# A change to a kernel

A Trainium2 kernel in Tile. Each change is traced through the code before it is run; then its result is given, and at the end why.

## The inputs

The reference program's inputs, by name, type and shape:

~~~text
x: float32 [1, 256, 256, 128]
L0_conv_ln_scale: float32 [128]
L0_conv_ln_bias: float32 [128]
L0_conv_Wq: float32 [128, 128]
L0_conv_Wk: float32 [128, 128]
L0_conv_Wv: float32 [128, 128]
L0_conv_Wb: float32 [128, 4]
L0_conv_Wg: float32 [128, 128]
L0_conv_Wo: float32 [128, 128]
L1_conv_Wf: float32 [128, 128]
L1_conv_bf: float32 [128]
L1_conv_Wi: float32 [128, 128]
L1_conv_bi: float32 [128]
L1_conv_Wd: float32 [128, 128]
L1_conv_bd: float32 [128]
L1_conv_A_real: float32 [64, 7, 7]
L1_conv_A_imag: float32 [64, 7, 7]
L1_conv_B_real: float32 [64, 7, 7]
L1_conv_B_imag: float32 [64, 7, 7]
L2_conv_ln_in_w: float32 [128]
L2_conv_ln_in_b: float32 [128]
L2_conv_p_in_w: float32 [256, 128]
L2_conv_g_in_w: float32 [256, 128]
L2_conv_ln_out_w: float32 [128]
L2_conv_ln_out_b: float32 [128]
L2_conv_p_out_w: float32 [128, 128]
L2_conv_g_out_w: float32 [128, 128]
L3_conv_kernel: float32 [3, 3, 128, 128]
L3_conv_bias: float32 [128]
L3_conv_W: float32 [128, 128]
~~~

## The kernel

This version passes the check below. Parts that the changes do not touch are left out, as marked.

~~~python
import math
from contextlib import ExitStack
import numpy as np
import concourse.bass as bass
from concourse import mybir
from concourse._compat import with_exitstack
F32 = mybir.dt.float32
AF = mybir.ActivationFunctionType
ALU = mybir.AluOpType
AX = mybir.AxisListType
PSUM = bass.MemoryType.PSUM
DRAM = bass.MemoryType.DRAM
NOSYNC = mybir.DependencyInfo(mybir.DependencyClass.NoSync, mybir.DependencyReason.DATA)
P = 128
N = 256
NPIX = N * N
NCH = NPIX // 512
NH, HD = 4, 32
KS = 7
HC = P // 2
LN_EPS = 1e-5
LN_EXP = "natural_log_exp_and_others"
EXP_TANH = "exp_and_others"
SIGMOID = "sigmoid_and_others"
class Kernel:
    def __init__(self, tc, ins, out):
        self.tc, self.nc, self.out = tc, tc.nc, out
        self.i = ins
        self.last = {}
    def chain(self, key, ins):
        prev = self.last.get(key)
        if prev is not None:
            self.tc.add_manual_dep(ins.ins, prev, NOSYNC, reason=key)
        self.last[key] = ins.ins.name
        return ins
    def act(self, out, in_, func, bias=0.0, scale=1.0, **kw):
        return self.nc.scalar.activation(out, in_, func, bias=bias, scale=scale, **kw)
    def table(self, name, key="table"):
        return self.chain(key, self.nc.scalar.preload_act_table_set(name))
    def mm(self, out, lhsT, rhs, start=True, stop=True):
        return self.nc.tensor.matmul(out, lhsT, rhs, start=start, stop=stop)
    def column(self, pool, src, name):
        t = pool.tile([src.shape[0], 1], F32, name=name)
        self.nc.sync.dma_start(t, src.rearrange("(c o) -> c o", o=1))
        return t
    def load(self, pool, src, name):
        t = pool.tile(list(src.shape), F32, name=name)
        self.nc.sync.dma_start(t, src)
        return t
    def group_affine(self, pool, psum, stats, group, tag, whole=False):
        nc = self.nc
        mv = pool.tile([P, 2], F32, name=f"mv{tag}")
        nc.vector.bn_aggr(mv, stats)
        pm = psum.tile([P, 2], F32, name=f"pm{tag}", tag="gn")
        self.mm(pm[:, 0:1], group, mv[:, 0:1])
        mg = pool.tile([P, 1], F32, name=f"mg{tag}")
        nc.vector.tensor_copy(mg, pm[:, 0:1])
        d = pool.tile([P, 1], F32, name=f"gd{tag}")
        nc.vector.tensor_sub(d, mv[:, 0:1], mg)
        v = pool.tile([P, 1], F32, name=f"gv{tag}")
        nc.vector.scalar_tensor_tensor(v, d, d, mv[:, 1:2], ALU.mult, ALU.add)
        pv = psum.tile([P, 2], F32, name=f"pv{tag}", tag="gn")
        self.mm(pv[:, 0:1], group, v)
        sd = pool.tile([P, 1], F32, name=f"sd{tag}")
        self.chain("table", self.act(sd, pv[:, 0:1], AF.Sqrt, bias=self.eps))
        ab = pool.tile([P, 2], F32, name=f"ab{tag}")
        nc.vector.reciprocal(ab[:, 0:1], sd)
        nc.vector.scalar_tensor_tensor(ab[:, 1:2], mg, -1.0, ab[:, 0:1], ALU.mult, ALU.mult)
        if whole:
            return ab, mg, sd
        return ab
    def centering(self, pool, psum, ab, tag):
        lc = pool.tile([P, P], F32, name=f"lc{tag}")
        self.nc.vector.tensor_scalar_mul(lc, self.cmat, ab[:, 0:1])
        pc = psum.tile([P, 2], F32, name=f"pc{tag}", tag="gn")
        self.mm(pc[:, 0:1], self.cmat, ab[:, 1:2])
        cb = pool.tile([P, 1], F32, name=f"cb{tag}")
        self.nc.vector.tensor_copy(cb, pc[:, 0:1])
        return lc, cb
    def layer_norm(self, out, src, lc, cb, work, psum, key):
        nc = self.nc
        n = src.shape[-1]
        zc = psum.tile([P, n], F32, name="zc", tag="zc")
        self.mm(zc, lc, src)
        sq = work.tile([P, n], F32, name="sq", tag="sq")
        self.act(sq, zc, AF.Square, bias=cb)
        var = psum.tile([P, n], F32, name="var", tag="var")
        self.mm(var, self.omat, sq)
        rs = work.tile([P, n], F32, name="rs", tag="rs")
        self.chain(key, self.act(rs, var, AF.Ln, bias=self.eps))
        self.chain(key, self.act(rs, rs, AF.Exp, scale=-0.5))
        nc.vector.scalar_tensor_tensor(out, zc, cb, rs, ALU.add, ALU.mult)
    def constants(self, pool):
        nc = self.nc
        self.ident = self.load(pool, self.i["c_ident"], "ident")
        self.cmat = self.load(pool, self.i["c_center"], "cmat")
        self.omat = self.load(pool, self.i["c_mean"], "omat")
        self.g4 = self.load(pool, self.i["c_group4"], "g4")
        self.eps = pool.tile([P, 1], F32, name="eps")
        nc.vector.memset(self.eps, LN_EPS)
        self.eps8 = pool.tile([P, 1], F32, name="eps8")
        nc.vector.memset(self.eps8, 1e-8)
        self.zero = pool.tile([P, 1], F32, name="zero")
        nc.vector.memset(self.zero, 0.0)
        self.one = pool.tile([P, 1], F32, name="one")
        nc.vector.memset(self.one, 1.0)
    def transpose_in(self, xT, stats):
        nc, tc = self.nc, self.tc
        x = self.i["x"].rearrange("b h w c -> (b h w) c")
        with ExitStack() as c:
            io = c.enter_context(tc.tile_pool(name="p0", bufs=3))
            ps = c.enter_context(tc.tile_pool(name="p0s", bufs=3, space=PSUM))
            for b in range(NPIX // 1024):
                xin = io.tile([P, 8, P], F32, name="xin")
                nc.sync.dma_start(xin, x[b * 1024:(b + 1) * 1024].rearrange("(p t) c -> p t c", t=8))
                xo = io.tile([P, P, 8], F32, name="xo")
                pt = ps.tile([P, 8, P], F32, name="pt")
                for t in range(8):
                    nc.tensor.transpose(pt[:, t, :], xin[:, t, :], self.ident)
                for h in range(2):
                    o, i = xo[:, :, 4 * h:4 * h + 4], pt[:, 4 * h:4 * h + 4, :].rearrange("c t p -> c p t")
                    if h:
                        nc.scalar.copy(o, i)
                    else:
                        nc.vector.tensor_copy(o, i)
                xf = xo.rearrange("c p t -> c (p t)")
                for h in range(2):
                    nc.vector.bn_stats(stats[:, 2 * b + h, :], xf[:, h * 512:(h + 1) * 512])
                nc.gpsimd.dma_start(xT[:, b * 1024:(b + 1) * 1024], xf)
    def attention(self, xT, x1T, znT, biasD, stats0, stats1):
        nc, tc, I = self.nc, self.tc, self.i
        with ExitStack() as c:
            wp = c.enter_context(tc.tile_pool(name="aw", bufs=1))
            with ExitStack() as c1:
                ps0 = c1.enter_context(tc.tile_pool(name="awp", bufs=2, space=PSUM))
                ab = self.group_affine(wp, ps0, stats0, self.g4, "0")
                lc, cb = self.centering(wp, ps0, ab, "0")
                lns = self.column(wp, I["L0_conv_ln_scale"], "lns")
                lnb = self.column(wp, I["L0_conv_ln_bias"], "lnb")
                w, wb, raws = {}, {}, {}
                self.lnb = lnb
                for nm, f in (("q", -1.0 / math.sqrt(HD)), ("k", 1.0), ("v", 1.0), ("g", 1.0), ("b", -1.0)):
                    raw = raws[nm] = self.load(wp, I["L0_conv_W" + nm], "raw" + nm)
                    m = raw.shape[1]
                    pb = ps0.tile([P, 2], F32, name="pb" + nm, tag="gn")
                    self.mm(pb[:m, 0:1], raw, lnb)
                    wb[nm] = wp.tile([m, 1], F32, name="wb" + nm)
                    nc.vector.tensor_scalar_mul(wb[nm], pb[:m, 0:1], 0.5 if nm == "g" else f)
                    w[nm] = wp.tile([P, m], F32, name="w" + nm)
                    nc.vector.tensor_scalar(w[nm], raw, lns, f, ALU.mult, ALU.mult)
                wb["gn"] = wp.tile([P, 1], F32, name="wbgn")
                nc.vector.tensor_scalar_mul(wb["gn"], wb["g"], -2.0)
                vbl = wp.tile([P, P], F32, name="vbl")
                nc.vector.tensor_copy(vbl, lnb.to_broadcast([P, P]))
                pvb = ps0.tile([P, P], F32, name="pvb")
                self.mm(pvb, vbl, raws["v"])
                vb = wp.tile([P, P], F32, name="vb")
                nc.vector.tensor_copy(vb, pvb)
                wo = {"f": self.load(wp, I["L0_conv_Wo"], "wo"), "h": wp.tile([P, P], F32, name="woh")}
                nc.vector.tensor_scalar_mul(wo["h"], wo["f"], 0.5)
            with ExitStack() as c1:
                io = c1.enter_context(tc.tile_pool(name="a1", bufs=3))
                work = c1.enter_context(tc.tile_pool(name="a1w", bufs=3))
                ps = c1.enter_context(tc.tile_pool(name="a1s", bufs=2, space=PSUM))
                self.table(LN_EXP)
                for b in range(NPIX // 1024):
                    xin = io.tile([P, 1024], F32, name="xin")
                    nc.sync.dma_start(xin, xT[:, b * 1024:(b + 1) * 1024])
                    zn = io.tile([P, 1024], F32, name="zn")
                    bi = io.tile([NH, 1024], F32, name="bi")
                    for h in range(2):
                        s = slice(h * 512, (h + 1) * 512)
                        self.layer_norm(zn[:, s], xin[:, s], lc, cb, work, ps, "table")
                        pb = ps.tile([NH, 512], F32, name="pbias")
                        self.mm(pb, w["b"], zn[:, s])
                        nc.vector.tensor_scalar_add(bi[:, s], pb, wb["b"])
                    nc.gpsimd.dma_start(znT[:, b * 1024:(b + 1) * 1024], zn)
                    nc.gpsimd.dma_start(biasD[:, b * 1024:(b + 1) * 1024], bi)
            flag = self.bounded(wp, raws, w, wb)
            self.last = {}
            with tc.If(flag > 0) as small:
                self.attend_bounded(xT, x1T, znT, biasD, w, wb, vb, wo, stats1)
            self.last = {}
            with small.Else():
                self.attend_any(xT, x1T, znT, biasD, w, wb, wo, stats1)
            self.last = {}
    def bounded(self, wp, raws, w, wb):
        nc, tc = self.nc, self.tc
        V = nc.vector
        with ExitStack() as c:
            sp = c.enter_context(tc.tile_pool(name="bd", bufs=1))
            ps = c.enter_context(tc.tile_pool(name="bdp", bufs=1, space=PSUM))
            m32 = self.load(sp, self.i["c_block32"], "m32")
            wide = sp.tile([P, P], F32, name="wide")
            V.tensor_copy(wide.rearrange("c (h d) -> c h d", h=NH), w["b"].unsqueeze(2).to_broadcast([P, NH, HD]))
            bcol = {}
            sums = sp.tile([P, 8], F32, name="sums")
            junk = sp.tile([P, P], F32, name="junk")
            gram = {}
            for nm, t in (("q", w["q"]), ("k", w["k"]), ("g", w["g"]), ("b", wide)):
                pg = ps.tile([P, P], F32, name="gram" + nm)
                self.mm(pg, t, t)
                gram[nm] = sp.tile([P, P], F32, name="gr" + nm)
                V.tensor_copy(gram[nm], pg)
            V.tensor_tensor(junk, gram["q"], gram["k"], ALU.mult)
            V.tensor_tensor(junk, junk, m32, ALU.mult)
            V.tensor_reduce(sums[:, 0:1], junk, AX.X, ALU.add)
            for n, nm in ((1, "q"), (2, "k"), (5, "g"), (6, "b")):
                j2 = sp.tile([P, P], F32, name="j" + nm)
                V.tensor_tensor(j2, gram[nm], self.ident, ALU.mult)
                V.tensor_reduce(sums[:, n:n + 1], j2, AX.X, ALU.add)
            V.tensor_tensor(sums[:, 3:4], wb["q"], wb["q"], ALU.mult)
            V.tensor_tensor(sums[:, 4:5], wb["k"], wb["k"], ALU.mult)
            pb = ps.tile([P, 2], F32, name="pbw")
            rawb = sp.tile([P, P], F32, name="rawb")
            V.tensor_copy(rawb.rearrange("c (h d) -> c h d", h=NH), raws["b"].unsqueeze(2).to_broadcast([P, NH, HD]))
            self.mm(pb[:, 0:1], rawb, self.lnb)
            cst = sp.tile([P, 2], F32, name="cst")
            V.tensor_copy(cst[:, 0:1], pb[:, 0:1])
            V.tensor_copy(cst[:, 1:2], wb["g"])
            c2 = sp.tile([P, 2], F32, name="c2")
            V.tensor_tensor(c2, cst, cst, ALU.mult)
            ph = ps.tile([P, 5], F32, name="phs")
            self.mm(ph, m32, sums[:, 0:5])
            hs = sp.tile([P, 5], F32, name="hs5")
            V.tensor_copy(hs, ph)
            t = sp.tile([P, 8], F32, name="terms")
            V.tensor_scalar_mul(t[:, 0:1], hs[:, 0:1], float(P * P))
            V.tensor_tensor(t[:, 1:2], hs[:, 1:2], hs[:, 4:5], ALU.mult)
            V.tensor_tensor(t[:, 2:3], hs[:, 2:3], hs[:, 3:4], ALU.mult)
            V.tensor_scalar_mul(t[:, 1:3], t[:, 1:3], float(P))
            V.tensor_tensor(t[:, 3:4], hs[:, 3:4], hs[:, 4:5], ALU.mult)
            V.tensor_scalar_mul(t[:, 4:6], sums[:, 5:7], float(P))
            V.tensor_copy(t[:, 6:8], c2)
            self.chain("table", self.act(t, t, AF.Sqrt))
            tot = sp.tile([P, 1], F32, name="tot")
            V.tensor_reduce(tot, t, AX.X, ALU.add)
            pt = ps.tile([1, P], F32, name="ptot")
            nc.tensor.transpose(pt, tot, self.ident)
            top = sp.tile([1, 2], F32, name="top")
            V.tensor_reduce(top[:, 0:1], pt, AX.X, ALU.max)
            V.tensor_scalar(top[:, 1:2], top[:, 0:1], 30.0, 0.0, ALU.is_lt, ALU.add)
            fl = wp.tile([1, 1], mybir.dt.int32, name="flag")
            V.tensor_copy(fl, top[:, 1:2])
            return nc.values_load(fl[0:1, 0:1])
    def attend_bounded(self, xT, x1T, znT, biasD, w, wb, vb, wo, stats1):
        nc, tc = self.nc, self.tc
        V = nc.vector
        with ExitStack() as c:
            cp = c.enter_context(tc.tile_pool(name="f0", bufs=1))
            tab = nc.scalar.preload_act_table_set(LN_EXP)
            def act(*a, **k):
                ins = self.act(*a, **k)
                tc.add_manual_dep(ins.ins, tab.ins.name, NOSYNC, reason="table")
                return ins
            ones = cp.tile([P, HD], F32, name="ones")
            V.memset(ones, 1.0)
            bT = cp.tile([P, NH, 2, N], F32, name="bT")
            with ExitStack() as c1:
                bp = c1.enter_context(tc.tile_pool(name="f1", bufs=1))
                ps = c1.enter_context(tc.tile_pool(name="f1s", bufs=2, space=PSUM))
                bias = bp.tile([P, 2, NH, N], F32, name="bias")
                for jc in range(2):
                    nc.sync.dma_start(bias[:, jc], biasD.rearrange("h (j k) -> j h k", k=N)[jc * P:(jc + 1) * P])
                for h in range(NH):
                    pt = ps.tile([P, 2, 2, P], F32, name="pbt")
# ... lines 267 to 270 left out
            io = c.enter_context(tc.tile_pool(name="f2", bufs=2))
            pj = c.enter_context(tc.tile_pool(name="f3", bufs=3))
            hp = c.enter_context(tc.tile_pool(name="f4", bufs=2))
            ps = c.enter_context(tc.tile_pool(name="f5", bufs=2, space=PSUM))
# ... lines 275 to 278 left out
            def chunk(rp):
                m = rp // 2
                if m not in loaded:
                    cols = slice(m * 1024, m * 1024 + 1024)
                    zn = io.tile([P, 1024], F32, name="zn2")
                    nc.sync.dma_start(zn, znT[:, cols])
                    xr = io.tile([P, 1024], F32, name="xr", bufs=3)
                    nc.sync.dma_start(xr, xT[:, cols])
                    loaded[m] = zn, xr
                s = slice((rp % 2) * 512, (rp % 2) * 512 + 512)
                return tuple(x[:, s] for x in loaded[m])
            def project(rp, nm):
# ... lines 291 to 293 left out
                o = pj.tile([P, 4, P] if nm == "v" else [P, 512], F32, name="t" + nm)
                if nm == "v":
                    pv = ps.tile([P, 4, P], F32, name="ppv", tag="pj")
# ... lines 297 to 299 left out
                else:
                    pp = ps.tile([P, 512], F32, name="pp" + nm, tag="pj")
# ... lines 302 to 307 left out
            def score(i):
                if i >= N:
                    return
                q, k, r = t[i // 2, "q"], t[i // 2, "k"], i % 2
                sc = [ps.tile([P, 2, 2, N], F32, name="sc", tag="sc") for _ in range(2)]
                for kc in range(2):
                    for h in range(NH):
                        hs = slice(h * HD, (h + 1) * HD)
                        mm(sc[h // 2][:, h % 2, kc, :], k[hs, r * N + kc * P:r * N + (kc + 1) * P],
                                q[hs, r * N:(r + 1) * N])
                for p2 in range(2):
                    e[i, p2] = sc[p2]
            def exponent(i, p2):
                if i >= N:
                    return
                x = hp.tile([P, 2, 2, N], F32, name="e", bufs=7)
                tt(x, e[i, p2], bT[:, 2 * p2:2 * p2 + 2], ALU.add)
                act_t(x, x, AF.Exp, scale=-1.0)
                e[i, p2] = x
            def values(i):
                v, r = t[i // 2, "v"], i % 2
                nd[i] = ps.tile([P, 2, N], F32, name="nd", tag="nd")
# ... lines 330 to 335 left out
                d = dn[i] = hp.tile([P, N], F32, name="dn")
# ... lines 337 to 339 left out
            def divide(i):
                if i < 0:
                    return
                if i % 2 == 0:
                    og[i // 2] = pj.tile([P, 512], F32, name="og")
                rows = slice((i % 2) * N, (i % 2 + 1) * N)
                tt(og[i // 2][:, rows], nd[i][:, 0, :], dn[i], ALU.mult)
            def output(rp):
# ... lines 348 to 350 left out
                if rp % 2 == 0:
                    x1s[rp // 2] = io.tile([P, 1024], F32, name="x1")
                x1 = x1s[rp // 2]
                s = slice((rp % 2) * 512, (rp % 2) * 512 + 512)
                px = ps.tile([P, 512], F32, name="px", tag="pj")
# ... lines 356 to 380 left out
    def attend_any(self, xT, x1T, znT, biasD, w, wb, wo, stats1):
        nc, tc = self.nc, self.tc
        with ExitStack() as c:
            cp = c.enter_context(tc.tile_pool(name="g0", bufs=1))
            bias = cp.tile([P, 2, NH, N], F32, name="bias")
            for jc in range(2):
                nc.sync.dma_start(bias[:, jc], biasD.rearrange("h (j k) -> j h k", k=N)[jc * P:(jc + 1) * P])
            io = c.enter_context(tc.tile_pool(name="a2", bufs=2))
            pj = c.enter_context(tc.tile_pool(name="a2w", bufs=2))
            hp = c.enter_context(tc.tile_pool(name="a2h", bufs=4))
            ps = c.enter_context(tc.tile_pool(name="a2s", bufs=2, space=PSUM))
            with tc.For_i(0, N // 2) as rp:
                zn = io.tile([P, 512], F32, name="zn2")
                nc.sync.dma_start(zn, znT[:, bass.ds(rp * 512, 512)])
                xr = io.tile([P, 512], F32, name="xr")
                nc.sync.dma_start(xr, xT[:, bass.ds(rp * 512, 512)])
                x1 = io.tile([P, 512], F32, name="x1")
                self.attend(rp, zn, xr, x1, w, wb, wo["h"], bias, pj, hp, ps, stats1)
                nc.sync.dma_start(x1T[:, bass.ds(rp * 512, 512)], x1)
    def attend(self, rp, zn, xr, x1, w, wb, wo, bias, pj, hp, ps, stats1):
        nc = self.nc
        z = zn
        proj = {}
        for nm in ("q", "k", "g"):
            pp = ps.tile([P, 512], F32, name="pp" + nm, tag="pj")
            self.mm(pp, w[nm], z)
            t = pj.tile([P, 512], F32, name="t" + nm)
            if nm == "q":
                self.act(t, pp, AF.Identity, bias=wb["q"])
            elif nm == "k":
                nc.vector.tensor_scalar_add(t, pp, wb["k"])
            else:
                self.act(t, pp, AF.Tanh, bias=wb["g"], scale=0.5)
                nc.vector.tensor_scalar_add(t, t, 1.0)
            proj[nm] = t
        pv = ps.tile([P, 4, P], F32, name="ppv", tag="pj")
        for ch in range(4):
            self.mm(pv[:, ch, :], z[:, ch * P:(ch + 1) * P], w["v"])
        v = pj.tile([P, 4, P], F32, name="tv")
        nc.scalar.copy(v, pv)
        q, k = proj["q"], proj["k"]
        po = ps.tile([P, 2, N], F32, name="po", tag="po", bufs=1)
        for r in range(2):
            for h in range(NH):
                hs = slice(h * HD, (h + 1) * HD)
                sc = ps.tile([P, 2, N], F32, name="sc", tag="sc", bufs=3)
                for jc in range(2):
                    c0 = r * N + jc * P
                    self.mm(sc[:, jc, :], q[hs, c0:c0 + P], k[hs, r * N:(r + 1) * N])
                st = hp.tile([P, 2, N], F32, name="st")
                nc.vector.tensor_tensor(st, sc, bias[:, :, h, :], ALU.add)
                nm = hp.tile([P, 2], F32, name="nm")
                nc.vector.tensor_reduce(nm, st, AX.X, ALU.min)
                su = hp.tile([P, 2], F32, name="su")
                for jc in range(2):
                    self.act(st[:, jc, :], st[:, jc, :], AF.Exp, bias=nm[:, jc:jc + 1], scale=-1.0,
                             accum_out=su[:, jc:jc + 1])
                nc.vector.reciprocal(su, su)
                dg = hp.tile([P, 2, P], F32, name="dg")
                for jc in range(2):
                    nc.vector.tensor_scalar_mul(dg[:, jc, :], self.ident, su[:, jc:jc + 1])
                pe = ps.tile([P, 2, N], F32, name="pe", tag="pe")
# ... lines 443 to 445 left out
                at = hp.tile([P, 2, N], F32, name="at")
                if h % 2:
                    nc.scalar.copy(at, pe)
                else:
                    nc.vector.tensor_copy(at, pe)
                for kc in range(2):
                    self.mm(po[hs, r, :], v[:, 2 * r + kc, hs], at[:, kc, :], start=kc == 0, stop=kc == 1)
        og = pj.tile([P, 512], F32, name="og")
        nc.vector.scalar_tensor_tensor(og, po.rearrange("c r j -> c (r j)"), wb["v"], proj["g"], ALU.add, ALU.mult)
        px = ps.tile([P, 512], F32, name="px", tag="pj")
        self.mm(px, wo, og)
        nc.vector.tensor_tensor(x1, px, xr, ALU.add)
        nc.vector.bn_stats(stats1[:, bass.ds(rp, 1), :].rearrange("p a b -> p (a b)"), x1)
    def spectra(self, HD_, name):
        nc, tc, I = self.nc, self.tc, self.i
        with ExitStack() as c:
            sp = c.enter_context(tc.tile_pool(name=name, bufs=1))
            ps = c.enter_context(tc.tile_pool(name=name + "s", bufs=2, space=PSUM))
            tu = self.load(sp, I["c_rows"], "tu")
            H = sp.tile([46, N, HC], F32, name="H")
            for n, (re, im) in enumerate((("A_real", "A_imag"), ("B_real", "B_imag"))):
                kr, ki = (I["L1_conv_" + x].rearrange("c p q -> p c q") for x in (re, im))
                ka = sp.tile([3 * KS, HC, 2 * KS], F32, name=f"ka{n}")
                nc.vector.memset(ka, 0.0)
                for p0, q0, src in ((0, 0, kr), (0, KS, ki), (KS, 0, ki), (2 * KS, KS, kr)):
                    nc.sync.dma_start(ka[p0:p0 + KS, :, q0:q0 + KS], src)
                o = 32 * n
                for c0 in range(0, HC, 4):
                    ph = ps.tile([P, 4, N], F32, name="ph", tag=f"ph{n}")
                    for cc in range(4):
                        self.mm(ph[o:o + 2 * KS, cc, :], ka[:, c0 + cc, :], tu)
                    dst = H[o:o + 2 * KS, :, c0:c0 + 4].rearrange("q u c -> q c u")
                    if n:
                        nc.scalar.copy(dst, ph[o:o + 2 * KS])
                    else:
                        nc.vector.tensor_copy(dst, ph[o:o + 2 * KS])
                nc.sync.dma_start(HD_[n], H[o:o + 2 * KS])
    def recurrence(self, x1T, x2T, HD_, stats1, stats2):
        nc, tc, I = self.nc, self.tc, self.i
        V = nc.vector
        MUL, ADD, SUB, MAX = ALU.mult, ALU.add, ALU.subtract, ALU.max
        NB = N // 4
        with ExitStack() as c:
            wp = c.enter_context(tc.tile_pool(name="rw", bufs=1))
            ev = wp.tile([P, 2 * N], F32, name="ev")
            for o in range(0, P, 32):
                nc.sync.dma_start(ev[o:o + 2 * KS], I["c_cols"])
            negid = wp.tile([P, P], F32, name="negid")
            V.tensor_scalar_mul(negid, self.ident, -1.0)
            l95 = wp.tile([P, 1], F32, name="l95")
            V.memset(l95, math.log(0.95))
            gw, gb = {}, {}
            with tc.tile_pool(name="rwp", bufs=2, space=PSUM) as ps0:
                ab = self.group_affine(wp, ps0, stats1, self.g4, "1")
                abc = wp.tile([P, 2, 2], F32, name="abc")
                for half in range(2):
                    for ri in range(2):
                        nc.sync.dma_start(abc[half * HC:(half + 1) * HC, ri, :], ab[ri * HC:(ri + 1) * HC, :])
                for g, add in (("f", 2.0), ("i", 0.0), ("d", 0.0)):
                    raw = self.load(wp, I["L1_conv_W" + g], "rw" + g)
                    bv = I["L1_conv_b" + g].rearrange("(r c) -> c r", c=HC)
                    b0 = wp.tile([P, 2], F32, name="rb" + g)
                    pb = ps0.tile([P, 2], F32, name="rpb" + g, tag="gn")
                    for half in range(2):
                        hs = slice(half * HC, (half + 1) * HC)
                        with nc.allow_non_contiguous_dma("a bias vector"):
                            nc.sync.dma_start(b0[hs, :], bv)
                        for ri in range(2):
                            self.mm(pb[hs, ri:ri + 1], raw[:, ri * HC:(ri + 1) * HC], ab[:, 1:2])
                    gb[g] = wp.tile([P, 2], F32, name="gb" + g)
                    V.scalar_tensor_tensor(gb[g], b0, add, pb, ADD, ADD)
                    gw[g] = wp.tile([P, P], F32, name="gw" + g)
                    V.tensor_scalar_mul(gw[g], raw, ab[:, 0:1])
                gbn = wp.tile([P, 2], F32, name="gbn")
                V.tensor_scalar_mul(gbn, gb["d"], -1.0)
            io = c.enter_context(tc.tile_pool(name="r1", bufs=2))
            tp = c.enter_context(tc.tile_pool(name="r1t", bufs=2))
            ps = c.enter_context(tc.tile_pool(name="r1s", bufs=2, space=PSUM))
            wide = lambda n, bufs=None: tp.tile([P, 2, 512], F32, name=n, bufs=bufs)
            thin = lambda n, bufs=None: tp.tile([P, 512], F32, name=n, tag=n.rstrip("0123456789"), bufs=bufs)
            both = lambda t: t.unsqueeze(1).to_broadcast([P, 2, 512])
            ch = lambda ins: self.chain("table", ins)
            D = [{} for _ in range(NB)]
            def tt(out, a, b_, op):
                V.tensor_tensor(out, a, b_, op)
                return out
            def stt(out, a, s, b_, op0, op1):
                V.scalar_tensor_tensor(out, a, s, b_, op0, op1)
                return out
            def square(name, a):
                t = thin(name, 3)
                self.act(t, a, AF.Square)
                return t
            def total(pairs, name, n=1):
                z = ps.tile([P, n, 512], F32, name=name, tag="y" if n == 2 else "s", bufs=1 if n == 2 else 2)
                for i, terms in enumerate(pairs):
                    for k, (m, t) in enumerate(terms):
                        self.mm(z[:, i], m, t, start=k == 0, stop=k == len(terms) - 1)
                return z
            def load(b):
                d = D[b]
                xf = d["xf"] = io.tile([P, 1024], F32, name="xf", bufs=3)
                nc.sync.dma_start(xf, x1T[:, b * 1024:(b + 1) * 1024])
                xc = d["xc"] = io.tile([P, 2, 512], F32, name="xc")
                for half in range(2):
                    src = x1T[:, b * 1024 + half * 512:b * 1024 + (half + 1) * 512]
                    nc.sync.dma_start(xc[half * HC:(half + 1) * HC], src.rearrange("(r c) n -> c r n", c=HC))
                hs = d["hs"] = io.tile([P, 2, HC], F32, name="hs")
                for n in range(2):
                    for r in range(2):
                        o = 64 * n + 32 * r
                        nc.sync.dma_start(hs[o:o + 2 * KS], HD_[n, :, b * 4 + r:b * 4 + 4:2, :])
            def gate(b, g):
                z = ps.tile([P, 2, 512], F32, name="z" + g, tag="z")
                for ri in range(2):
                    for half in range(2):
                        self.mm(z[half * HC:(half + 1) * HC, ri, :], gw[g][:, ri * HC:(ri + 1) * HC],
                                D[b]["xf"][:, half * 512:(half + 1) * 512])
                return z
            def spectrum(b, n, name):
                z = ps.tile([P, 2, 2, N], F32, name=name, tag="z")
                for r in range(2):
                    o = slice(64 * n + 32 * r, 64 * n + 32 * r + 2 * KS)
                    self.mm(z[:, r].rearrange("p i v -> p (i v)"), D[b]["hs"][o].rearrange("q h c -> q (h c)"), ev[o])
                return z
# ... lines 571 to 591 left out
            def gates(b):
# ... lines 593 to 601 left out
                A = d["A"] = wide("A")
# ... lines 603 to 628 left out
            def powers(b):
                d = D[b]
                tr, dn, u = d["t"], d["d"], d["t"]
                for n in (2, 4, 8, 16):
                    t2 = square(f"tq{n}", tr)
                    tr = stt(thin(f"tr{n}", 4), dn, -2.0, t2, MUL, ADD)
                    if n < 16:
                        dn = square(f"dn{n}", dn)
                        u = tt(thin(f"u{n}", 3), u, tr, MUL)
                w2 = tt(thin("w2"), u, d["t"], MUL)
                d["w2"] = tt(w2, w2, tr, SUB)
                d["g"] = stt(thin("g"), w2, 0.5, u, MUL, SUB)
            def product(b):
                d = D[b]
                p = [tt(wide(f"y{i}", 1), d["A"], both(d["v"][:, i]), MUL) for i in range(2)]
                d["av"] = total([[(self.ident, p[0][:, 0]), (negid, p[1][:, 1])],
                                 [(self.ident, p[0][:, 1]), (self.ident, p[1][:, 0])]], "av", 2)
            def inverse(b):
                d = D[b]
                ch(self.act(d["D"], d["D"], AF.Ln))
                ch(self.act(d["D"], d["D"], AF.Exp, scale=-1.0))
            def output(b):
# ... lines 651 to 657 left out
                po = ps.tile([P, 2, 512], F32, name="po", tag="y", bufs=1)
# ... lines 659 to 666 left out
                x2 = io.tile([P, 1024], F32, name="x2")
# ... lines 668 to 688 left out
    def triangle(self, x2T, x3T, leftD, rightD, gateD, prodD, stats2, stats3):
        nc, tc, I = self.nc, self.tc, self.i
        with ExitStack() as c:
            wp = c.enter_context(tc.tile_pool(name="tw", bufs=1))
            w, wb = {}, {}
            with tc.tile_pool(name="twp", bufs=2, space=PSUM) as ps0:
# ... lines 695 to 702 left out
                for nm, m, c0, sc, bb, f in (("pl", "p", 0, lnw, lnb, 1.0), ("pr", "p", P, lnw, lnb, 1.0),
# ... lines 704 to 706 left out
                    pb = ps0.tile([P, 2], F32, name="tpb" + nm, tag="gn")
                    self.mm(pb[:, 0:1], rw, bb)
                    wb[nm] = wp.tile([P, 1], F32, name="twb" + nm)
                    nc.vector.tensor_scalar_mul(wb[nm], pb[:, 0:1], f)
                    w[nm] = wp.tile([P, P], F32, name="tw" + nm)
                    nc.vector.tensor_scalar_mul(w[nm], rw, sc)
            with ExitStack() as c1:
                io = c1.enter_context(tc.tile_pool(name="t1", bufs=2))
                work = c1.enter_context(tc.tile_pool(name="t1w", bufs=3))
                ps = c1.enter_context(tc.tile_pool(name="t1s", bufs=2, space=PSUM))
                for b in range(NPIX // 1024):
                    cols = slice(b * 1024, (b + 1) * 1024)
                    xin = io.tile([P, 1024], F32, name="xin")
                    nc.sync.dma_start(xin, x2T[:, cols])
                    zn = work.tile([P, 1024], F32, name="zn")
                    outs = {nm: io.tile([P, 1024], F32, name="t" + nm) for nm in ("l", "r", "e")}
# ... lines 723 to 727 left out
                    for h in range(2):
                        s = slice(h * 512, (h + 1) * 512)
                        for nm in ("l", "r"):
                            pg = ps.tile([P, 512], F32, name="pg", tag="pg")
                            self.mm(pg, w["g" + nm], zn[:, s])
                            sg = work.tile([P, 512], F32, name="sg")
                            self.chain("table", self.act(sg, pg, AF.Tanh, bias=wb["g" + nm], scale=0.5))
                            nc.vector.tensor_scalar(sg, sg, 0.5, 0.5, ALU.mult, ALU.add)
                            pp = ps.tile([P, 512], F32, name="pp", tag="pp")
                            self.mm(pp, w["p" + nm], zn[:, s])
                            nc.vector.scalar_tensor_tensor(outs[nm][:, s], pp, wb["p" + nm], sg, ALU.add, ALU.mult)
                        pg = ps.tile([P, 512], F32, name="pge", tag="pg")
# ... lines 740 to 743 left out
            with ExitStack() as c1:
                io = c1.enter_context(tc.tile_pool(name="t2", bufs=3))
                ps = c1.enter_context(tc.tile_pool(name="t2s", bufs=2, space=PSUM))
                for d in range(P):
                    lr = io.tile([P, 2, 2, N], F32, name="lr")
                    rk = []
                    for n, src in enumerate((leftD, rightD)):
                        nc.sync.dma_start(lr[:, n], src[d].rearrange("(p a k) -> p a k", p=P, a=2))
                        pt = ps.tile([P, 2, 2, P], F32, name=f"pt{n}", tag=f"pt{n}")
# ... lines 753 to 755 left out
                        t = io.tile([P, 2, 2, P] if n == 0 else [P, 2, P, 2], F32, name=f"k{n}")
# ... lines 757 to 762 left out
                    po = ps.tile([P, 2, N], F32, name="po")
# ... lines 764 to 767 left out
                    o = io.tile([P, 2, N], F32, name="o")
                    self.act(o, po, AF.Copy, scale=1.0 / N)
                    nc.gpsimd.dma_start(prodD[d].rearrange("(p a j) -> p a j", p=P, a=2), o)
            with ExitStack() as c1:
                io = c1.enter_context(tc.tile_pool(name="t3", bufs=3))
                work = c1.enter_context(tc.tile_pool(name="t3w", bufs=3))
                ps = c1.enter_context(tc.tile_pool(name="t3s", bufs=2, space=PSUM))
                self.table(LN_EXP)
                for b in range(NPIX // 1024):
                    cols = slice(b * 1024, (b + 1) * 1024)
                    pr, ga, xin = (io.tile([P, 1024], F32, name=n) for n in ("pr", "ga", "xin"))
# ... lines 779 to 781 left out
                    x3 = io.tile([P, 1024], F32, name="x3")
                    for h in range(2):
                        s = slice(h * 512, (h + 1) * 512)
                        on = work.tile([P, 512], F32, name="on")
                        self.layer_norm(on, pr[:, s], self.cmat, self.zero, work, ps, "table")
                        py = ps.tile([P, 512], F32, name="py")
                        self.mm(py, w["o"], on)
                        y = work.tile([P, 512], F32, name="y")
# ... lines 790 to 794 left out
    def convolution(self, x3T, stats3):
        nc, tc, I = self.nc, self.tc, self.i
        V, G = nc.vector, nc.gpsimd
        MUL, ADD, SUB = ALU.mult, ALU.add, ALU.subtract
        out = self.out.rearrange("b h (p t) c -> (b h) p (t c)", t=2)
        ROWS, W = 16, N + 2
        with ExitStack() as c:
            wp = c.enter_context(tc.tile_pool(name="cw", bufs=1))
            U = wp.tile([P, 6, 3, P], F32, name="U")
            bw = wp.tile([P, 1], F32, name="bw")
            with ExitStack() as c0:
                ps0 = c0.enter_context(tc.tile_pool(name="cwp", bufs=2, space=PSUM))
                wt = c0.enter_context(tc.tile_pool(name="cwt", bufs=1))
# ... lines 808 to 810 left out
                kw = wt.tile([P, 3, 3, P], F32, name="kw")
                for t in range(9):
                    pk = ps0.tile([P, P], F32, name="cpk")
# ... lines 814 to 816 left out
                h = wt.tile([P, 3, P], F32, name="h")
                e = wt.tile([P, 3, P], F32, name="e")
# ... lines 819 to 832 left out
                pb = ps0.tile([P, 2], F32, name="cpb", tag="gn")
                self.mm(pb[:, 0:1], wd, bv)
                V.tensor_tensor(bw, pb[:, 0:1], mg, ADD)
                dg = wt.tile([P, P], F32, name="dg3")
# ... lines 837 to 839 left out
            io = c.enter_context(tc.tile_pool(name="c1", bufs=2))
            tp = c.enter_context(tc.tile_pool(name="c2", bufs=1))
            yp = c.enter_context(tc.tile_pool(name="c3", bufs=2))
            pm = c.enter_context(tc.tile_pool(name="c1m", bufs=1, space=PSUM))
            ps = c.enter_context(tc.tile_pool(name="c1s", bufs=2, space=PSUM))
            NB = N // ROWS
            xps, vs, tmp, late = {}, {}, {}, []
            def normalise(blk):
# ... lines 848 to 851 left out
                xr = io.tile([P, ROWS + 2, N], F32, name="xr", bufs=1)
                xp = xps[blk] = io.tile([P, ROWS + 4, W], F32, name="xp")
# ... lines 854 to 864 left out
            def transform(blk, part):
# ... lines 866 to 870 left out
                T = lambda n: tp.tile([P, 4, W], F32, name=n)
                if part == 0:
                    v = vs[blk] = io.tile([P, 6, 4, W], F32, name="v")
# ... lines 874 to 890 left out
            def store(row, y):
                pt = ps.tile([P, 2, 2, P], F32, name="pt")
                yt = y.rearrange("c (g p t) -> c g t p", g=2, t=2)
                for g in range(2):
                    for t in range(2):
                        nc.tensor.transpose(pt[:, g, t, :], yt[:, g, t, :], self.ident)
                o = yp.tile([P, 2, 2 * P], F32, name="o", bufs=4)
                nc.scalar.copy(o, pt.rearrange("p g t c -> p g (t c)"))
                nc.sync.dma_start(out[row:row + 5:4].rearrange("g p c -> p g c"), o)
            def products(blk, half):
                v, m = vs[blk], {}
                for i in (1, 2, 3, 4, 0, 5):
                    m[i] = pm.tile([P, 2, N], F32, name=f"m{i}")
                    for dx in range(3):
                        self.mm(m[i], U[:, i, dx, :], v[:, i, 2 * half:2 * half + 2, dx:dx + N],
                                start=dx == 0, stop=dx == 2)
                    if late:
                        store(*late.pop(0))
                return {i: t.rearrange("c g w -> c (g w)") for i, t in m.items()}
            def rows(blk, half, m):
                Y = lambda n: yp.tile([P, 512], F32, name=n)
                m2, m4, p_, q_, r_, s_ = (Y(n) for n in ("m2s", "m4s", "p", "q", "r", "s"))
                nc.scalar.copy(m2, m[2])
                V.scalar_tensor_tensor(p_, m[1], bw, m2, ADD, ADD)
                V.scalar_tensor_tensor(q_, m[1], bw, m2, ADD, SUB)
                nc.scalar.copy(m4, m[4])
                V.tensor_tensor(r_, m[3], m4, ADD)
                V.tensor_tensor(s_, m[3], m4, SUB)
# ... lines 919 to 925 left out
                for k in (1, 2, 0, 3):
                    late.append((blk * ROWS + 8 * half + k, y[k]))
            normalise(0)
            normalise(1)
            transform(0, 0)
            transform(0, 1)
            for blk in range(NB):
                for half in range(2):
                    m = products(blk, half)
# ... lines 935 to 939 left out
    def run(self, ctx):
        nc, tc = self.nc, self.tc
        const = ctx.enter_context(tc.tile_pool(name="const", bufs=1))
        dram = ctx.enter_context(tc.tile_pool(name="dram", bufs=1, space=DRAM))
        image = lambda n: dram.tile([P, NPIX], F32, name=n)
        self.constants(const)
        stats = {n: const.tile([P, NCH, 6], F32, name="stats" + n) for n in "0123"}
        xT, x1T, x2T, x3T, znT = (image(n) for n in ("xT", "x1T", "x2T", "x3T", "znT"))
        biasD = dram.tile([NH, NPIX], F32, name="biasD")
        HD_ = dram.tile([2, 2 * KS, N, HC], F32, name="HD")
        leftD, rightD, gateD, prodD = (image(n) for n in ("leftD", "rightD", "gateD", "prodD"))
        self.transpose_in(xT, stats["0"])
        self.spectra(HD_, "sp")
        self.attention(xT, x1T, znT, biasD, stats["0"], stats["1"])
        self.recurrence(x1T, x2T, HD_, stats["1"], stats["2"])
        self.triangle(x2T, x3T, leftD, rightD, gateD, prodD, stats["2"], stats["3"])
        self.convolution(x3T, stats["3"])
@with_exitstack
def tile_kernel(ctx: ExitStack, tc, ins, out):
    Kernel(tc, ins, out).run(ctx)
def constants():
    f = np.float32
    eye = np.eye(P)
    c = np.arange(P)
    g4 = (c[:, None] // 4 == c[None, :] // 4) / 4.0
    ang = 2 * np.pi * ((np.arange(KS)[:, None] + (N - KS) // 2) * np.arange(N)[None, :] % N) / N
    co, si = np.cos(ang), np.sin(ang)
    rows = np.concatenate([co, si, -si], 0)
    cols = np.concatenate([np.concatenate([co, -si], 1), np.concatenate([si, co], 1)], 0)
    a = {"c_ident": eye, "c_center": eye - 1.0 / P, "c_mean": np.full((P, P), 1.0 / P), "c_group4": g4,
         "c_rows": rows, "c_cols": cols,
         "c_block32": c[:, None] // HD == c[None, :] // HD}
    return {k: np.ascontiguousarray(v.astype(f)) for k, v in a.items()}
_RENAMED = {"L2_conv_p_in_w": "L2_p_in", "L2_conv_g_in_w": "L2_g_in", "L2_conv_p_out_w": "L2_p_out",
            "L2_conv_g_out_w": "L2_g_out", "L3_conv_kernel": "L3_kernel"}
def arrays_of(inputs):
    arrays = constants()
    for name, a in inputs.items():
        a = np.asarray(a)
        if name in _RENAMED:
            if name == "L3_conv_kernel":
                a = a.reshape(9, P, P).transpose(2, 0, 1)
            else:
                a = a.T
            name = _RENAMED[name]
        arrays[name] = np.ascontiguousarray(a)
    return arrays
def kernel(**inputs):
    import concourse.bacc as bacc
    import concourse.tile as tile
    from concourse.bass_utils import run_bass_kernel_spmd
    nc = bacc.Bacc("TRN2", target_bir_lowering=False, num_devices=1)
    arrays = arrays_of(inputs)
    aps = {n: nc.dram_tensor(f"in_{n}_dram", a.shape, mybir.dt.from_np(a.dtype), kind="ExternalInput").ap()
           for n, a in arrays.items()}
    out = nc.dram_tensor("out_0_dram", (1, N, N, P), F32, kind="ExternalOutput").ap()
    with tile.TileContext(nc) as tc:
        tile_kernel(tc, aps, out)
    r = run_bass_kernel_spmd(nc, [{f"in_{n}_dram": a for n, a in arrays.items()}], core_ids=[0])
    return r.results[0]["out_0_dram"]
~~~

## The check

Each version is built for the chip and then run in the instruction-level simulator with its race detector on. The run must end, and the outputs must be finite and agree with the reference within bounds. A version can fail by a data race, a semaphore race, a deadlock, NaN or inf, wrong values, a read of memory that it has not written, or a refusal by the build. The simulator fills memory that was never written with NaN and refuses most reads of bytes that still belong to an earlier tile. Tile gives a tile its slot at its first write; tiles of one tag take their slots in the order in which the code first writes them, while other ready work may be reordered; a deadlock over slots is found when the kernel is built.

## Change 1, to the kernel above

~~~diff
--- before.py
+++ after.py
@@ -104,13 +104,34 @@
         nc.vector.memset(self.zero, 0.0)
         self.one = pool.tile([P, 1], F32, name="one")
         nc.vector.memset(self.one, 1.0)
-    def transpose_in(self, xT, stats):
-        nc, tc = self.nc, self.tc
-        x = self.i["x"].rearrange("b h w c -> (b h w) c")
+    def transpose_in(self, xT, HD_, stats):
+        nc, tc, I = self.nc, self.tc, self.i
+        x = I["x"].rearrange("b h w c -> (b h w) c")
         with ExitStack() as c:
+            sp = c.enter_context(tc.tile_pool(name="sp", bufs=1))
             io = c.enter_context(tc.tile_pool(name="p0", bufs=3))
-            ps = c.enter_context(tc.tile_pool(name="p0s", bufs=3, space=PSUM))
-            for b in range(NPIX // 1024):
+            ps = c.enter_context(tc.tile_pool(name="p0s", bufs=2, space=PSUM))
+            tu = self.load(sp, I["c_rows"], "tu")
+            H = sp.tile([46, N, HC], F32, name="H")
+            ka = []
+            for n, (re, im) in enumerate((("A_real", "A_imag"), ("B_real", "B_imag"))):
+                kr, ki = (I["L1_conv_" + y].rearrange("c p q -> p c q") for y in (re, im))
+                k = sp.tile([3 * KS, HC, 2 * KS], F32, name=f"ka{n}")
+                nc.vector.memset(k, 0.0)
+                for p0, q0, src in ((0, 0, kr), (0, KS, ki), (KS, 0, ki), (2 * KS, KS, kr)):
+                    nc.scalar.dma_start(k[p0:p0 + KS, :, q0:q0 + KS], src)
+                ka.append(k)
+            def spectrum(g):
+                n, c0 = divmod(4 * g, HC)
+                o = 32 * n
+                ph = ps.tile([P, 4, N], F32, name="ph")
+                for cc in range(4):
+                    self.mm(ph[o:o + 2 * KS, cc, :], ka[n][:, c0 + cc, :], tu)
+                nc.scalar.copy(H[o:o + 2 * KS, :, c0:c0 + 4].rearrange("q u c -> q c u"), ph[o:o + 2 * KS])
+                if c0 + 4 == HC:
+                    nc.sync.dma_start(HD_[n], H[o:o + 2 * KS])
+            NB = NPIX // 1024
+            for b in range(NB):
                 xin = io.tile([P, 8, P], F32, name="xin")
                 nc.sync.dma_start(xin, x[b * 1024:(b + 1) * 1024].rearrange("(p t) c -> p t c", t=8))
                 xo = io.tile([P, P, 8], F32, name="xo")
@@ -127,6 +148,10 @@
                 for h in range(2):
                     nc.vector.bn_stats(stats[:, 2 * b + h, :], xf[:, h * 512:(h + 1) * 512])
                 nc.gpsimd.dma_start(xT[:, b * 1024:(b + 1) * 1024], xf)
+                if 8 <= b < 56:
+                    g = b - 8
+                    if g % 3 < 2:
+                        spectrum(g // 3 * 2 + g % 3)
     def attention(self, xT, x1T, znT, biasD, stats0, stats1):
         nc, tc, I = self.nc, self.tc, self.i
         with ExitStack() as c:
@@ -162,20 +187,40 @@
                 io = c1.enter_context(tc.tile_pool(name="a1", bufs=3))
                 work = c1.enter_context(tc.tile_pool(name="a1w", bufs=3))
                 ps = c1.enter_context(tc.tile_pool(name="a1s", bufs=2, space=PSUM))
+                wbb = wp.tile([P, 1], F32, name="wbb4")
+                nc.vector.memset(wbb, 0.0)
+                for k in range(4):
+                    nc.vector.tensor_copy(wbb[32 * k:32 * k + NH], wb["b"])
                 self.table(LN_EXP)
-                for b in range(NPIX // 1024):
-                    xin = io.tile([P, 1024], F32, name="xin")
-                    nc.sync.dma_start(xin, xT[:, b * 1024:(b + 1) * 1024])
-                    zn = io.tile([P, 1024], F32, name="zn")
-                    bi = io.tile([NH, 1024], F32, name="bi")
+                ch = lambda ins: self.chain("table", ins)
+                for b in range(NPIX // 2048):
+                    zn = io.tile([P, 2048], F32, name="zn")
+                    xin = io.tile([P, 2048], F32, name="xin")
+                    nc.sync.dma_start(xin, xT[:, b * 2048:(b + 1) * 2048])
                     for h in range(2):
-                        s = slice(h * 512, (h + 1) * 512)
-                        self.layer_norm(zn[:, s], xin[:, s], lc, cb, work, ps, "table")
-                        pb = ps.tile([NH, 512], F32, name="pbias")
-                        self.mm(pb, w["b"], zn[:, s])
-                        nc.vector.tensor_scalar_add(bi[:, s], pb, wb["b"])
-                    nc.gpsimd.dma_start(znT[:, b * 1024:(b + 1) * 1024], zn)
-                    nc.gpsimd.dma_start(biasD[:, b * 1024:(b + 1) * 1024], bi)
+                        zc = ps.tile([P, 2, 512], F32, name="zc")
+                        var = ps.tile([P, 2, 512], F32, name="var", bufs=1)
+                        sq = work.tile([P, 2, 512], F32, name="sq")
+                        rs = work.tile([P, 2, 512], F32, name="rs")
+                        for k in range(2):
+                            s = h * 1024 + k * 512
+                            self.mm(zc[:, k], lc, xin[:, s:s + 512])
+                        self.act(sq, zc, AF.Square, bias=cb)
+                        for k in range(2):
+                            self.mm(var[:, k], self.omat, sq[:, k])
+                        ch(self.act(rs, var, AF.Ln, bias=self.eps))
+                        ch(self.act(rs, rs, AF.Exp, scale=-0.5))
+                        nc.vector.scalar_tensor_tensor(zn[:, h * 1024:(h + 1) * 1024], zc.rearrange("p k n -> p (k n)"), cb,
+                                                       rs.rearrange("p k n -> p (k n)"), ALU.add, ALU.mult)
+                    pb = ps.tile([P, 512], F32, name="pbias")
+                    for k in range(4):
+                        self.mm(pb[32 * k:32 * k + NH], w["b"], zn[:, k * 512:(k + 1) * 512])
+                    bi = io.tile([P, 512], F32, name="bi")
+                    nc.vector.tensor_scalar_add(bi[:P - 32 + NH], pb[:P - 32 + NH], wbb[:P - 32 + NH])
+                    nc.gpsimd.dma_start(znT[:, b * 2048:(b + 1) * 2048], zn)
+                    for k in range(4):
+                        s = b * 2048 + k * 512
+                        nc.gpsimd.dma_start(biasD[:, s:s + 512], bi[32 * k:32 * k + NH])
             flag = self.bounded(wp, raws, w, wb)
             self.last = {}
             with tc.If(flag > 0) as small:
@@ -456,30 +501,6 @@
         self.mm(px, wo, og)
         nc.vector.tensor_tensor(x1, px, xr, ALU.add)
         nc.vector.bn_stats(stats1[:, bass.ds(rp, 1), :].rearrange("p a b -> p (a b)"), x1)
-    def spectra(self, HD_, name):
-        nc, tc, I = self.nc, self.tc, self.i
-        with ExitStack() as c:
-            sp = c.enter_context(tc.tile_pool(name=name, bufs=1))
-            ps = c.enter_context(tc.tile_pool(name=name + "s", bufs=2, space=PSUM))
-            tu = self.load(sp, I["c_rows"], "tu")
-            H = sp.tile([46, N, HC], F32, name="H")
-            for n, (re, im) in enumerate((("A_real", "A_imag"), ("B_real", "B_imag"))):
-                kr, ki = (I["L1_conv_" + x].rearrange("c p q -> p c q") for x in (re, im))
-                ka = sp.tile([3 * KS, HC, 2 * KS], F32, name=f"ka{n}")
-                nc.vector.memset(ka, 0.0)
-                for p0, q0, src in ((0, 0, kr), (0, KS, ki), (KS, 0, ki), (2 * KS, KS, kr)):
-                    nc.sync.dma_start(ka[p0:p0 + KS, :, q0:q0 + KS], src)
-                o = 32 * n
-                for c0 in range(0, HC, 4):
-                    ph = ps.tile([P, 4, N], F32, name="ph", tag=f"ph{n}")
-                    for cc in range(4):
-                        self.mm(ph[o:o + 2 * KS, cc, :], ka[:, c0 + cc, :], tu)
-                    dst = H[o:o + 2 * KS, :, c0:c0 + 4].rearrange("q u c -> q c u")
-                    if n:
-                        nc.scalar.copy(dst, ph[o:o + 2 * KS])
-                    else:
-                        nc.vector.tensor_copy(dst, ph[o:o + 2 * KS])
-                nc.sync.dma_start(HD_[n], H[o:o + 2 * KS])
     def recurrence(self, x1T, x2T, HD_, stats1, stats2):
         nc, tc, I = self.nc, self.tc, self.i
         V = nc.vector
@@ -948,8 +969,7 @@
         biasD = dram.tile([NH, NPIX], F32, name="biasD")
         HD_ = dram.tile([2, 2 * KS, N, HC], F32, name="HD")
         leftD, rightD, gateD, prodD = (image(n) for n in ("leftD", "rightD", "gateD", "prodD"))
-        self.transpose_in(xT, stats["0"])
-        self.spectra(HD_, "sp")
+        self.transpose_in(xT, HD_, stats["0"])
         self.attention(xT, x1T, znT, biasD, stats["0"], stats["1"])
         self.recurrence(x1T, x2T, HD_, stats["1"], stats["2"])
         self.triangle(x2T, x3T, leftD, rightD, gateD, prodD, stats["2"], stats["3"])
~~~

### Trace

1. Hunks in order.
- Hunk 1: `transpose_in` takes over the spectra work. New pool `sp` holds `tu`, `H`, `ka0` and `ka1`. PSUM pool `p0s` goes from 3 to 2 bufs and gains tag `ph` [P,4,256]. The `ka` loads move to the scalar queue, and both copies into `H` run on ScalarE.
- Hunk 2: `spectrum` is called inside the block loop for `8 <= b < 56`.
- Hunk 3: the layer-norm pass uses 2048-column blocks. New are `wbb`, `zc` [P,2,512] with 2 bufs, `var` [P,2,512] with 1 buf, and `pb` [P,512] written in four partition strips. `bi` is now [P,512].
- Hunks 4 and 5: `spectra` and its call are removed.

2. PSUM in `p0s`. `pt` is 8×128×4 = 4096 B, 2 banks, times 2 = 4 banks. `ph` is 4×256×4 = 4096 B, 2 banks, times 2 = 4 banks. The total is 8 of 8 banks, which fits.

3. SBUF in `transpose_in`, per partition. `H` is 256×64×4 = 64 KiB. `ka0` and `ka1` are 64×14×4 = 3584 B each, and `tu` is 1 KiB. `xin` and `xo` take 4 KiB × 3 each, 24 KiB. The `const` pool holds four stats tiles of 3 KiB and about 2 KiB more. The sum is near 110 KiB against about 208 KiB.

4. Does `spectrum` cover all 32 groups? With g = b − 8 running 0..47, the index is `g // 3 * 2 + g % 3` when `g % 3 < 2`.
- g=0 gives 0, g=1 gives 1, g=2 is skipped, g=3 gives 2.
- g=22 gives 15, g=24 gives 16.
- g=45 gives 30, g=46 gives 31, g=47 is skipped.

Inside, `divmod(4 * g, HC)` maps index 15 to n=0, c0=60, so `HD_[0]` is stored after its sixteenth copy. Index 16 maps to n=1, c0=0, o=32, and index 31 stores `HD_[1]` from partitions 32..45. Every column group of `H` is written before its store.

5. Bits in `ph`. Four matmuls write partitions o..o+13, two per bank, each with start and stop set. None accumulates, so clearing the bits loses nothing. The copy reads `ph[o:o + 2 * KS]`, exactly the partitions written. The `ka` tiles are written by `memset(k, 0.0)` and then by the DMAs, and Tile orders those writes on the same tile. One tag `ph` now serves both n; each tile is read only in its own strip.

6. Removed block. `spectra` held no explicit waits. `recurrence` reads `HD_`, a DRAM pool tile whose writers moved earlier and are still tracked.

7. PSUM in `a1s`. `zc` is 2 banks × 2 = 4, `var` is 2 banks × 1 = 2, and `pbias` is 1 bank × 2 = 2. The total is 8 banks. Pool `awp` has closed at the end of its `ExitStack`. Slot order: `var` for h=1 needs the `Ln` of h=0 to finish, and that depends on `sq` of h=0. No cycle forms.

8. SBUF in `a1` and `a1w`. `zn` and `xin` take 8 KiB × 3 each, `bi` 2 KiB × 3, `sq` and `rs` 4 KiB × 3 each, 78 KiB in all. That is far below the limit.

9. Layer-norm arithmetic. For b=0, h=1, k=1, s = 1536 and `zc[:, 1]` covers columns 1536..2047. The output slice `zn[:, 1024:2048]` matches `zc.rearrange("p k n -> p (k n)")`. Each matmul writes 512 fp32, one bank. The `scalar_tensor_tensor` has one PSUM tensor input, `zc`, with `rs` in SBUF. ScalarE's `Square` and VectorE's read of `zc` are ordered through `sq`, `var` and `rs`. For the last trip, b=31, the columns end at 65536 = NPIX.

10. `wbb`. `memset(wbb, 0.0)` writes all 128 partitions. The copies then place `wb["b"]` (partitions 0..3) at 0, 32, 64 and 96. Each copy has one input, so the two-input quadrant hang does not apply. For k=1..3 the output starts in another quadrant than the input; the Trainium skill, VectorE: DVE Perf Modes, models differing input and output start quadrants as a held instruction. A refusal here is possible but not shown.

11. The bias matmuls. `self.mm(pb[32 * k:32 * k + NH], w["b"], zn[:, k * 512:(k + 1) * 512])` has M = NH = 4. The outputs start at 0, 32, 64 and 96, which are the column tile positions. They are column tiles of one bank on disjoint quadrants, not row tiles. The written partitions are 0..3, 32..35, 64..67 and 96..99, 16 in all.

12. Does the reader stay inside those strips? The line is `nc.vector.tensor_scalar_add(bi[:P - 32 + NH], pb[:P - 32 + NH], wbb[:P - 32 + NH])`. The bound is 128 − 32 + 4 = 100, so it reads PSUM partitions 0..99. Partitions 4..31, 36..63 and 68..95 have no writer under the name `pbias`. No memset of `pb` appears in the hunk. The Trainium skill, PSUM — Partial Sum Buffer, states that on the inactive partitions of a written quadrant a matmul leaves the data untouched, so the four matmuls do not fill these rows.

13. What those bytes hold at b=0. By step 2, `p0s` occupied all 8 banks: four through `pt`, written on all 128 partitions, and four through `ph`, written on 0..13 and 32..45. Whichever bank `pbias` receives, partitions 4..13 were written by an earlier tile. The read therefore touches bytes that still belong to `pt`, `ph` or an `awp` tile, and the simulator refuses such a read. This holds on the first trip and on every schedule.

14. Downstream of that read. The stores use `bi[32 * k:32 * k + NH]` only, to `biasD[:, s:s + 512]` with s = b×2048 + k×512, which matches the strip's columns. Stale or NaN rows would not reach the output, so the fault is the read itself. `wbb` was zeroed to cover the gap rows; `pb` was not.

15. The readers of `znT` and `biasD` in `attend_bounded` are partly left out; the layouts of both tensors are unchanged.

16. Weighing. Space, coverage, slot order and arithmetic close in steps 2 to 9. A build refusal of the cross-quadrant copies or of the output at partition 96 would come earlier, but it is only possible. The read of `pb[:100]` over 84 partitions that no instruction of this tile wrote is certain at b=0. The forecast is a failure by a read of memory not written by the tile.

Verdict before the run: it reads memory that it has not written, or goes out of bounds (chance of passing: 12 in 100).

### Result

The version read memory that it had not written, or went out of bounds.

~~~text
RuntimeError: Attempt to read data for psum tensor pbias_1529 (id: 110) accessed memory that's potentially conflicting with
  - ph_732 (line 127, id: 47)
  - ph_1237 (line 127, id: 87)
~~~

## Trying a fix

Steps 12 and 13 found it: the add reads `pb[:100]`, here `pbias_1529`, while M = 4 fills 16 of those rows. `ph_732` and `ph_1237`, both line 127, still own gap bytes. Zero-padding the weight to 32 columns fills every quadrant and keeps the single add.

~~~diff
--- before.py
+++ after.py
@@ -190,4 +190,7 @@
                 wbb = wp.tile([P, 1], F32, name="wbb4")
                 nc.vector.memset(wbb, 0.0)
+                wbpad = wp.tile([P, 32], F32, name="wbpad")
+                nc.vector.memset(wbpad, 0.0)
+                nc.vector.tensor_copy(wbpad[:, :NH], w["b"])
                 for k in range(4):
                     nc.vector.tensor_copy(wbb[32 * k:32 * k + NH], wb["b"])
@@ -215,5 +218,5 @@
                     pb = ps.tile([P, 512], F32, name="pbias")
                     for k in range(4):
-                        self.mm(pb[32 * k:32 * k + NH], w["b"], zn[:, k * 512:(k + 1) * 512])
+                        self.mm(pb[32 * k:32 * k + 32], wbpad, zn[:, k * 512:(k + 1) * 512])
                     bi = io.tile([P, 512], F32, name="bi")
                     nc.vector.tensor_scalar_add(bi[:P - 32 + NH], pb[:P - 32 + NH], wbb[:P - 32 + NH])
~~~

Four matmuls with M = 32 write partitions 0 to 127, so the add over 0 to 99 meets only this tile's bytes. Rows 32k to 32k+3 keep their values and the rest are zero. `wbpad` costs 128 bytes a partition, PSUM stays at 8 banks, and `w["b"]` stays four wide for `bounded`. The remaining risk is a second fault behind the first, such as the copies across quadrants. Chance of passing: 88 in 100.

The patched version passed the check.

The run confirms that the read stays inside written rows and that no second fault was hidden behind it; the patched version was not run on a chip. The patch cures the fault: 32 stationary columns fill each strip before the single add, and its lines write no explicit wait. It gives up one small tile and two setup instructions. Four adds, each over its written strip alone, would be another place to mend.

## Why change 1 failed

The deciding rule is the check's: most reads of bytes that still belong to an earlier tile are refused, this add's included, even where the rows read are never stored. Before the change `pb` was `[NH, 512]`, written whole by one matmul and read whole, so the reader had no gap rows to cover.

On a chip (not run) the stale rows would land in rows of `bi` that no DMA stores, since only `bi[32 * k:32 * k + NH]` leaves. The add works per partition, so by the code only the checker objects.

The trace in hindsight. Step 12 decided it, with step 13 placing earlier tiles in the gap bytes. One side remark is false, and the verdict did not rest on it: step 10 says the Trainium skill, VectorE: DVE Perf Modes, models differing input and output start quadrants as a held instruction. That model compares an instruction's input start quadrant with that of the last read from the same memory, and its output start quadrant with that of the last write there; it does not compare an instruction's input with its own output. Step 13 left the owner open among `pt`, `ph` and an `awp` tile; the message names two `ph` tiles. The doubts of steps 10 and 16 are settled for the build: the failing version reached the simulator with the cross-quadrant copies into `wbb` and the matmul output at partition 96, and the patched version keeps the copies and an output that starts at 96, now 32 partitions high. Step 15 touched left-out lines and rested only on the unchanged layouts of `znT` and `biasD`.

To carry over. When several narrow matmul outputs are packed into partition strips of one PSUM tile and evacuated by one wide instruction, list the partitions the matmuls write and compare them with the range the reader covers; gap rows inside that range need a writer under that tile's name even if they are never stored, or the reader must leave them out.
